# A change to a kernel

A Trainium2 kernel in raw Bass. Each change is traced through the code before it is run; then its result is given, and at the end why.

## The inputs

The reference program's inputs, by name, type and shape:

~~~text
L0_attn_x: float32 [8, 512, 128]
L0_attn_Wq: float32 [128, 128]
L0_attn_bq: float32 [128]
L0_attn_Wk: float32 [128, 128]
L0_attn_bk: float32 [128]
L0_attn_Wv: float32 [128, 128]
L0_attn_bv: float32 [128]
L0_attn_Wo: float32 [128, 128]
L0_attn_bo: float32 [128]
L0_ffn_g1: float32 [128]
L0_ffn_be1: float32 [128]
L0_ffn_mix_w: float32 [128, 128]
L0_ffn_mix_b: float32 [128]
L0_ffn_g2: float32 [128]
L0_ffn_be2: float32 [128]
L0_ffn_router_w: float32 [128, 8]
L0_ffn_w1: float32 [8, 128, 512]
L0_ffn_b1: float32 [8, 512]
L0_ffn_w2: float32 [8, 512, 128]
L0_ffn_b2: float32 [8, 128]
L0_c: float32 [8, 128]
L0_wmod: float32 [128, 768]
L1_attn_phase: float32 [4, 128]
L1_attn_Wq: float32 [128, 512]
L1_attn_bq: float32 [512]
L1_attn_Wk: float32 [128, 512]
L1_attn_bk: float32 [512]
L1_attn_Wv: float32 [128, 512]
L1_attn_bv: float32 [512]
L1_attn_Wo: float32 [512, 128]
L1_attn_bo: float32 [128]
L1_ffn_Wqkv: float32 [6, 128, 3072]
L1_ffn_q_scale: float32 [6, 64]
L1_ffn_k_scale: float32 [6, 64]
L1_ffn_Wo: float32 [6, 1024, 128]
L1_ffn_ln_g: float32 [6, 128]
L1_ffn_ln_b: float32 [6, 128]
L1_ffn_W1: float32 [6, 128, 682]
L1_ffn_b1: float32 [6, 682]
L1_ffn_W2: float32 [6, 341, 128]
L1_ffn_b2: float32 [6, 128]
L1_c: float32 [8, 128]
L1_wmod: float32 [128, 768]
~~~

## The kernel

This version passes the check below. Parts that the changes do not touch are left out, as marked.

~~~python
from contextlib import ExitStack
import numpy as np
import concourse.bass as bass
from concourse import mybir
F32 = mybir.dt.float32
BF16 = mybir.dt.bfloat16
ACT = mybir.ActivationFunctionType
ALU = mybir.AluOpType
AX_X = mybir.AxisListType.X
B, T, D = 8, 512, 128
P = 128
TT = T // P
EPS = 1e-5
BANK = 512
# ... lines 15 to 19 left out
INNER = H2 * HD2
QK_SCALE = 8.0
DI = 341
PADW = WIN + 1
XW = PADW + T
LN_RANGE = 2.0 ** 20
def constants():
# ... lines 27 to 31 left out
    half = HD0 // 2
# ... lines 33 to 61 left out
    scale = (base[None, :] ** power[:, None]).astype(f)
    scale = np.concatenate([scale, scale], 1)
    sign = np.where(np.arange(HD2) < HD2 // 2, -1, 1).astype(f)
    cos, sin = np.cos(ang).astype(f), (np.sin(ang) * sign).astype(f)
    co = np.stack([cos * scale, cos / scale], 1).reshape(TT, P, 2, HD2).transpose(1, 0, 2, 3)
    si = np.stack([sin * scale, sin / scale], 1).reshape(TT, P, 2, HD2).transpose(1, 0, 2, 3)
# ... lines 68 to 83 left out
def prelude(core, A, C):
# ... lines 85 to 91 left out
    S = core
    with ExitStack() as ctx:
# ... lines 94 to 107 left out
        with nc.Block() as block:
            @block.sync
            def _(sp):
# ... lines 111 to 114 left out
                for n, ap in (("L0_attn_bk", S.bq[:, 1:2]), ("L0_attn_bq", S.bq[:, 0:1]), ("L0_attn_bo", S.bo0[:, :])):
# ... lines 116 to 127 left out
            def _(pe):
# ... lines 129 to 139 left out
                pe.matmul(pw[:, 1, 256:258], S.swap0[:, :], S.bq[:, 0:2], start=True, stop=True).then_inc(w_turned, 1)
                pe.wait_ge(silu_t_ready, 1)
                for l in range(2):
                    for j in range(6):
                        at = (l * 6 + j) * B
                        mm = pe.matmul(pm[:, 1, at:at + B], wmod[:, l, P * j:P * j + P], sct[:, l, :],
# ... lines 146 to 155 left out
            def _(act):
# ... lines 157 to 166 left out
                for n in range(B * TT // 4):
                    act.wait_ge(turned, n + 1)
                    act.activation(S.xr[:, n, :], px[:, n % 4, :], ACT.Identity).then_inc(taken, 1)
            @block.vector
            def _(dve):
# ... lines 172 to 174 left out
                dve.tensor_copy(S.w0[:, 0:4, :].rearrange("p n m -> p (n m)"), pw[:, 0, :])
                dve.wait_ge(w_turned, 2)
                dve.tensor_copy(S.w0[:, 4:6, :].rearrange("p n m -> p (n m)"), pw[:, 1, 0:256])
                dve.tensor_copy(S.bq[:, 2:4], pw[:, 1, 256:258])
# ... lines 179 to 197 left out
def norm_stage(core, source, target, scale, shift, batches=B, shifted_from=None):
    nc, S = core.nc, core
# ... lines 200 to 203 left out
    def stage(before):
        with ExitStack() as ctx:
# ... lines 206 to 208 left out
            with nc.Block() as block:
# ... lines 210 to 224 left out
                @block.scalar
                def _(act):
                    act.preload_act_table_set("natural_log_exp_and_others")
                    for n in range(batches + 1):
                        if n < batches:
                            act.wait_ge(centered, before + n + 1)
                            if n >= U:
                                act.wait_ge(done, before + n - U + 1)
                            act.activation(work[:, n % U, :], pc[:, n % U, :], ACT.Square).then_inc(squared, 1)
                        if n:
                            b = n - 1
                            u = b % U
                            act.wait_ge(var_done, before + b + 1)
                            act.activation(work[:, u, :], pv[:, u, :], ACT.Ln, bias=S.eps[:, 0:1]).then_inc(ln_step, 1)
                            act.wait_ge(ln_step, before + b + 1)
                            act.activation(work[:, u, :], work[:, u, :], ACT.Exp, scale=-0.5).then_inc(rstd_ready, 1)
                @block.vector
                def _(dve):
                    if shifted_from is not None:
                        for b in range(batches):
                            dve.tensor_copy(S.h[0:64, b, :], shifted_from[0:64, b, PADW:])
                            dve.tensor_copy(S.h[64:P, b, :], shifted_from[64:P, b, PADW - 1:PADW - 1 + T]).then_inc(S.shifted, 1)
                    for b in range(batches):
                        u = b % U
                        dve.wait_ge(rstd_ready, before + b + 1)
                        dve.tensor_tensor(work[:, u, :], pc[:, u, :], work[:, u, :], ALU.mult).then_inc(scaled, 1)
                        dve.wait_ge(scaled, before + b + 1)
                        dve.tensor_scalar(target(b), work[:, u, :], scale(b), shift(b), ALU.mult, ALU.add).then_inc(done, 1)
    return stage
def attention0(core):
    nc, S = core.nc, core
    names = ("proj_done rope_step q_ready parts_step v_done v_ready rep_done rep_taken score_done max_ready maxt_done "
             "part_step rows_ready gated st_done exp_done pv_done o_ready ot_done onorm_step of_done of_ready y_done "
             "x_ready hs_ready zeroed sel_ready rows_set").split()
    sm = {n: core.sem("a0_" + n) for n in names}
    NS = H0 * TT
    NE = NS // 2
    GH = 4
    NP = 3
    KR = NP * NP * HD0
    NPT = 6
    HH = H0 // 2
    MR = 96
    KM = MR + NP
    with ExitStack() as ctx:
        hs = core.sb(ctx, "a0_hs", [P, T])
        ta, tb = core.sb(ctx, "a0_ta", [P, 2, T]), core.sb(ctx, "a0_tb", [P, 2, T])
        qk = core.sb(ctx, "a0_qk", [P, 2, T])
        rest = core.sb(ctx, "a0_rest", [P, 2, T])
        parts = core.sb(ctx, "a0_parts", [P, NP, 2, T], BF16)
        sel = core.sb(ctx, "a0_sel", [P, 2, NP, H0, KR], BF16)
        qs = core.sb(ctx, "a0_stacked", [P, 2, H0, T], BF16)
        vv = core.sb(ctx, "a0_v", [P, TT, H0, 32])
        mx = core.sb(ctx, "a0_max", [P, 2, TT, HH])
        rem = core.sb(ctx, "a0_rem", [HH, 2, T])
        mid = core.sb(ctx, "a0_mid", [HH, T], BF16)
        mb = core.sb(ctx, "a0_maxparts", [96, T], BF16)
        pt = core.sb(ctx, "a0_probs", [P, NPT, T])
        os_ = core.sb(ctx, "a0_o", [P, 2, T])
        rc = core.sb(ctx, "a0_rsum", [P, TT, GH])
        on = core.sb(ctx, "a0_onorm", [P, TT, P])
        of = core.sb(ctx, "a0_of", [P, T])
        tx = core.sb(ctx, "a0_tx", [P, T])
        ring = core.ps(ctx, "a0_ring", [P, 4, BANK])
        og = core.ps(ctx, "a0_og", [P, 2, BANK])
        t1 = core.ps(ctx, "a0_t1", [P, BANK])
        t2 = core.ps(ctx, "a0_t2", [P, BANK])
        with nc.Block() as block:
            def sequences(eng, one):
                with eng.Fori(0, B - 1) as b:
                    one(b, False)
                one(B - 1, True)
            def head_of(n):
                return n // (GH * TT), n // GH % TT, n % GH
            @block.gpsimd
            def _(pool):
                pool.tensor_copy(hs[:, :], S.h[:, 0, :]).then_inc(sm["hs_ready"], 1)
                pool.memset(vv[:, :, :, :].rearrange("p c h m -> p (c h m)"), 0.0).then_inc(sm["zeroed"], 1)
# ... lines 303 to 308 stand in the diff
            @block.sync
            def _(sp):
                def rows(b, last):
                    for half in range(2):
                        sp.wait_ge(sm["part_step"], b * 12 + 6 * half + 6)
                        if half:
                            sp.wait_ge(sm["rows_ready"], (2 * b + 1) * 16 * NP)
                        for i in range(NP):
                            sp.dma_start(qs[MR + i:MR + i + 1, 0, HH * half:HH * half + HH, :],
                                         mb[32 * i:32 * i + HH, :]).then_inc(sm["rows_ready"], 16)
# ... lines 319 to 324 stand in the diff
                    else:
                        pe.wait_ge(sm["rope_step"], b * 4 + i)
                    pe.matmul(t2[:, :], S.w0[:, (0, 4, 1, 5)[i], :], hs[:, :], start=True, stop=True).then_inc(sm["proj_done"], 1)
                def one(b, last):
                    pe.wait_ge(sm["onorm_step"], b * 8 + 1)
                    for c in range(TT):
                        mm = pe.matmul(t1[:, P * c:P * c + P], hs[:, P * c:P * c + P], S.w0[:, 2, :], start=True, stop=True)
                    mm.then_inc(sm["v_done"], 1)
                    def stack(h):
                        if h == 0:
                            pe.wait_ge(sm["parts_step"], b * 4 + 4)
                            pe.wait_ge(sm["o_ready"], b * 4 + 1)
                        else:
                            pe.wait_ge(sm["rep_taken"], (b * H0 + h) * 2 - 1)
                        for x in range(2):
                            if h and x:
                                pe.wait_ge(sm["rep_taken"], (b * H0 + h) * 2)
                            for i in range(NP):
                                mm = pe.matmul(og[0:KR, x, :], sel[:, x, i, h, :], parts[:, i, x, :], start=(i == 0),
                                               stop=(i == NP - 1))
                            mm.then_inc(sm["rep_done"], 1)
                    def largest(h):
                        pe.wait_ge(sm["rep_taken"], (b * H0 + h) * 2 + 2)
                        for c in range(TT):
                            n = h * TT + c
                            if n >= 4 and n % 2 == 0:
                                pe.wait_ge(sm["max_ready"], b * NE + (n - 4) // 2 + 1)
                            pe.matmul(ring[:, n % 4, :], qs[0:KR, 0, h, P * c:P * c + P], qs[0:KR, 1, h, :], start=True,
                                      stop=True).then_inc(sm["score_done"], 1)
                    pe.wait_ge(sm["exp_done"], b * NE + 1)
                    def turn_maxima(half):
                        pe.wait_ge(sm["max_ready"], b * NE + NE // 2 * (half + 1))
                        if half == 0:
                            pe.wait_ge(sm["x_ready"], b + 1)
                        else:
                            pe.wait_ge(sm["part_step"], b * 12 + 6)
                        for c in range(TT):
                            tr = pe.transpose(t2[0:HH, P * c:P * c + P], mx[:, half, c, :], S.ident[:, :])
                        tr.then_inc(sm["maxt_done"], 1)
                    for h in range(H0 + 1):
                        if h < H0:
                            stack(h)
                        if h:
                            largest(h - 1)
                        if h == HH + 2:
                            turn_maxima(0)
                    turn_maxima(1)
                    def scores(n):
                        g, c, j = head_of(n)
                        if n in (0, NS // 2):
                            pe.wait_ge(sm["rows_ready"], (2 * b + n // (NS // 2) + 1) * 16 * NP)
                        if n >= 4 and n % 2 == 0:
                            pe.wait_ge(sm["exp_done"], b * NE + (n - 4) // 2 + 2)
                        pe.matmul(ring[:, n % 4, :], qs[0:KM, 1, GH * g + j, P * c:P * c + P], qs[0:KM, 0, GH * g + j, :],
                                  start=True, stop=True).then_inc(sm["st_done"], 1)
                    def weighted(n):
                        g, c, j = head_of(n)
                        pe.wait_ge(sm["exp_done"], b * NE + n // 2 + 2)
                        if n == 0:
                            pe.wait_ge(sm["v_ready"], b + 1)
                        if g >= 2 and n % (GH * TT) == 0:
                            pe.wait_ge(sm["o_ready"], b * 4 + g)
                        pe.matmul(og[32 * j:32 * j + 32, g % 2, :], vv[:, c, GH * g + j, :], pt[:, n % NPT, :], start=(c == 0),
                                  stop=(c == TT - 1)).then_inc(sm["pv_done"], 1)
                    def turn_out(g):
                        pe.wait_ge(sm["o_ready"], b * 4 + g + 2)
                        if g:
                            pe.wait_ge(sm["onorm_step"], b * 8 + 2 * g + 1)
                        for c in range(TT):
                            tr = pe.transpose(t1[:, P * c:P * c + P], os_[:, g % 2, P * c:P * c + P], S.ident[:, :])
                        tr.then_inc(sm["ot_done"], 1)
                    LAG = NPT
                    for n in range(0, NS + LAG, 2):
                        if n >= LAG:
                            weighted(n - LAG)
                            weighted(n - LAG + 1)
                        if n < NS:
                            scores(n)
                            scores(n + 1)
                        if n % (GH * TT) == 8 and n > GH * TT:
                            turn_out(n // (GH * TT) - 1)
                        if n == 16:
                            pe.wait_ge(sm["part_step"], b * 12 + 8)
                        if not last and n in (16, 20, 24, 28):
                            project(b + 1, n // 4 - 4)
                    turn_out(3)
                    pe.wait_ge(sm["onorm_step"], b * 8 + 9)
                    if not last:
                        pe.wait_ge(sm["rope_step"], b * 4 + 8)
                    for c in range(TT):
                        tr = pe.transpose(t2[:, P * c:P * c + P], on[:, c, :], S.ident[:, :])
                    tr.then_inc(sm["of_done"], 1)
# ... lines 417 to 425 stand in the diff
                def one(b, last):
                    def copy_out(g):
                        act.wait_ge(sm["pv_done"], b * NS + GH * TT * (g + 1))
                        if g >= 2:
                            act.wait_ge(sm["ot_done"], b * 4 + g - 1)
                        act.activation(os_[:, g % 2, :], og[:, g % 2, :], ACT.Identity).then_inc(sm["o_ready"], 1)
                    for h in range(H0):
                        for x in range(2):
                            act.wait_ge(sm["rep_done"], (b * H0 + h) * 2 + x + 1)
                            act.activation(qs[0:KR, x, h, :], og[0:KR, x, :], ACT.Identity).then_inc(sm["rep_taken"], 1)
                    for m in range(NE):
                        act.wait_ge(sm["st_done"], b * NS + 2 * m + 2)
                        if 2 * m >= NPT:
                            act.wait_ge(sm["pv_done"], b * NS + 2 * m - NPT + 2)
                        s, to = 2 * m % 4, 2 * m % NPT
                        act.activation(pt[:, to:to + 2, :], ring[:, s:s + 2, :], ACT.Exp,
                                       scale=float(HD0) ** -0.5).then_inc(sm["exp_done"], 1)
                        if m % 8 == 3 and m > 8:
                            copy_out(m // 8 - 1)
                    copy_out(3)
                    act.wait_ge(sm["of_done"], b + 1)
                    act.activation(of[:, :], t2[:, :], ACT.Identity).then_inc(sm["of_ready"], 1)
                act.preload_act_table_set("natural_log_exp_and_others")
                act.sem_inc(sm["exp_done"], 1)
                act.sem_inc(sm["o_ready"], 1)
# ... lines 451 to 470 stand in the diff
                    dve.wait_ge(sm["q_ready"], b + 1)
                    dve.tensor_copy(parts[:, 0, :, :], qk[:, :, :]).then_inc(sm["parts_step"], 1)
                    dve.wait_ge(sm["parts_step"], b * 4 + 1)
                    dve.tensor_tensor(rest[:, :, :], qk[:, :, :], parts[:, 0, :, :], ALU.subtract).then_inc(sm["parts_step"], 1)
                    dve.wait_ge(sm["parts_step"], b * 4 + 2)
                    dve.tensor_copy(parts[:, 1, :, :], rest[:, :, :]).then_inc(sm["parts_step"], 1)
                    dve.wait_ge(sm["parts_step"], b * 4 + 3)
                    dve.tensor_tensor(parts[:, 2, :, :], rest[:, :, :], parts[:, 1, :, :], ALU.subtract).then_inc(sm["parts_step"], 1)
                def one(b, last):
                    dve.wait_ge(sm["v_done"], b + 1)
                    dve.tensor_tensor(vv[:, :, :, 0:HD0], t1[:, :].rearrange("p (c h d) -> p c h d", c=TT, h=H0),
                                      S.bv0[:, :].rearrange("p (h d) -> p h d", h=H0).unsqueeze(1).broadcast_to([P, TT, H0, HD0]),
                                      ALU.add).then_inc(sm["v_ready"], 1)
                    def maxima(h):
                        for c in (0, 2):
                            m = h * TT + c
                            dve.wait_ge(sm["score_done"], b * NS + m + 2)
                            dve.tensor_reduce(mx[:, h // HH, c:c + 2, h % HH], ring[:, m % 4:m % 4 + 2, :], AX_X, ALU.max,
                                              negate=True).then_inc(sm["max_ready"], 1)
                    def split_maxima(half):
                        dve.wait_ge(sm["maxt_done"], 2 * b + half + 1)
                        if half:
                            dve.wait_ge(sm["rows_ready"], (2 * b + 1) * 16 * NP)
                        k = b * 12 + 6 * half
                        dve.tensor_copy(mb[0:HH, :], t2[0:HH, :]).then_inc(sm["part_step"], 1)
                        dve.wait_ge(sm["part_step"], k + 1)
                        dve.tensor_tensor(rem[:, 0, :], t2[0:HH, :], mb[0:HH, :], ALU.subtract).then_inc(sm["part_step"], 1)
                        dve.wait_ge(sm["part_step"], k + 2)
                        dve.tensor_copy(mid[:, :], rem[:, 0, :]).then_inc(sm["part_step"], 1)
                        dve.wait_ge(sm["part_step"], k + 3)
                        dve.tensor_copy(mb[32:32 + HH, :], mid[:, :]).then_inc(sm["part_step"], 1)
                        dve.tensor_tensor(rem[:, 1, :], rem[:, 0, :], mid[:, :], ALU.subtract).then_inc(sm["part_step"], 1)
                        dve.wait_ge(sm["part_step"], k + 5)
                        dve.tensor_copy(mb[64:64 + HH, :], rem[:, 1, :]).then_inc(sm["part_step"], 1)
                    for h in range(H0):
                        maxima(h)
                        if h == HH + 2:
# ... lines 508 to 514 stand in the diff
                        dve.reciprocal(rc[:, :, :], t[:, :, :, HD0]).then_inc(sm["onorm_step"], 1)
                        dve.wait_ge(sm["onorm_step"], b * 8 + 2 * g + 2)
                        o = on[:, :, GH * HD0 * g:GH * HD0 * (g + 1)].rearrange("p c (j d) -> p c j d", j=GH)
                        dve.tensor_tensor(o, t[:, :, :, 0:HD0], rc[:, :, :].unsqueeze(3).broadcast_to([P, TT, GH, HD0]),
                                          ALU.mult).then_inc(sm["onorm_step"], 1)
                    dve.wait_ge(sm["y_done"], b + 1)
                    dve.tensor_scalar(tx[:, :], t2[:, :], S.bo0[:, 0:1], S.mod[:, 0, 2, bass.ds(b, 1)], ALU.add,
                                      ALU.mult).then_inc(sm["gated"], 1)
                    dve.wait_ge(sm["gated"], b + 1)
                    dve.tensor_tensor(S.xr[:, b, :], S.xr[:, b, :], tx[:, :], ALU.add).then_inc(sm["x_ready"], 1)
                dve.sem_inc(sm["onorm_step"], 1)
                dve.sem_inc(sm["x_ready"], 1)
                dve.memset(sel[:, :, :, :, :].rearrange("p x i h m -> p (x i h m)"), 0.0).then_inc(sm["sel_ready"], 1)
                dve.wait_ge(sm["sel_ready"], 1)
                heads = S.identb[:, :].rearrange("p (h d) -> p h d", h=H0).unsqueeze(2).broadcast_to([P, H0, NP, HD0])
                for i in range(NP):
                    for x in range(2):
# ... lines 532 to 538 stand in the diff
    nc, S = core.nc, core
    loaded, mixed, step, done = core.sem("mix_loaded"), core.sem("mix_done"), core.sem("mix_step"), core.sem("mix_added")
    with ExitStack() as ctx:
        w = core.sb(ctx, "mix_w", [P, P])
        bias = core.sb(ctx, "mix_b", [P, 1])
        tmp = core.sb(ctx, "mix_tmp", [P, 4, T])
        pm = core.ps(ctx, "mix_ps", [P, 4, BANK])
        with nc.Block() as block:
            @block.sync
            def _(sp):
                sp.dma_start(w[:, :], A["L0_ffn_mix_w"]).then_inc(loaded, 16)
                sp.dma_start(bias[:, :], column(A["L0_ffn_mix_b"])).then_inc(loaded, 16)
            @block.tensor
            def _(pe):
                pe.wait_ge(loaded, 32)
                for b in range(B):
                    if b >= 4:
                        pe.wait_ge(step, b - 3)
                    pe.matmul(pm[:, b % 4, :], w[:, :], S.xa[:, b, PADW:], start=True, stop=True).then_inc(mixed, 1)
            @block.vector
            def _(dve):
                dve.wait_ge(loaded, 32)
                for b in range(B):
                    dve.wait_ge(mixed, b + 1)
                    dve.scalar_tensor_tensor(out=tmp[:, b % 4, :], in0=pm[:, b % 4, :], scalar=bias[:, 0:1],
                                             in1=S.xa[:, b, PADW:], op0=ALU.add, op1=ALU.add).then_inc(step, 1)
                    dve.wait_ge(step, b + 1)
                    dve.tensor_tensor(S.h[:, b, :], S.h[:, b, :], tmp[:, b % 4, :], ALU.add).then_inc(done, 1)
def router_stage(core, A, comb, b1t, b2t):
    nc, S = core.nc, core
    loaded = core.sem("rt_loaded")
    logits, biases, step = core.sem("rt_logits"), core.sem("rt_biases"), core.sem("rt_step")
    exp_done, turned, taken = core.sem("rt_exp"), core.sem("rt_turned"), core.sem("rt_taken")
    zeroed = core.sem("rt_zeroed")
    N = B * TT
    with ExitStack() as ctx:
        w = core.sb(ctx, "rt_w", [P, E0])
        b1 = core.sb(ctx, "rt_b1", [4 * E0, P])
        b2 = core.sb(ctx, "rt_b2", [E0, P])
        low = core.sb(ctx, "rt_lower", [P, E0 * E0])
        pr = core.sb(ctx, "rt_probs", [P, N, E0])
        mx, sm = core.sb(ctx, "rt_max", [P, N]), core.sb(ctx, "rt_sum", [P, N])
        gt, eq = core.sb(ctx, "rt_gt", [P, N, E0 * E0]), core.sb(ctx, "rt_eq", [P, N, E0 * E0])
        rank = core.sb(ctx, "rt_rank", [P, N, E0])
        part = core.sb(ctx, "rt_part", [P, 2, N, E0], BF16)
        parts = core.sb(ctx, "rt_parts", [P, N, 96])
        pl = core.ps(ctx, "rt_pl", [P, BANK])
        pb = core.ps(ctx, "rt_pb", [P, BANK])
        pt = core.ps(ctx, "rt_pt", [P, 4, BANK])
        with nc.Block() as block:
            @block.sync
            def _(sp):
                sp.dma_start(w[:, :], A["L0_ffn_router_w"]).then_inc(loaded, 16)
                sp.dma_start(b1[:, :], A["L0_ffn_b1"].rearrange("e (c p) -> (e c) p", p=P)).then_inc(loaded, 16)
                sp.dma_start(b2[:, :], A["L0_ffn_b2"]).then_inc(loaded, 16)
                sp.dma_start(low[:, :], A["lower"]).then_inc(loaded, 16)
            @block.tensor
            def _(pe):
                pe.wait_ge(loaded, 64)
                for n in range(N):
                    b, c = n // TT, n % TT
                    mm = pe.matmul(pl[:, E0 * n:E0 * n + E0], S.xa[:, b, PADW + P * c:PADW + P * c + P], w[:, :],
                                   start=True, stop=True)
                mm.then_inc(logits, 1)
                pe.transpose(pb[:, 0:32], b1[:, :], S.ident[0:32, 0:32])
                pe.transpose(pb[:, 32:40], b2[:, :], S.ident[0:8, 0:8]).then_inc(biases, 1)
                pe.wait_ge(step, 19)
                for b in range(B):
                    if b >= 4:
                        pe.wait_ge(taken, b - 3)
                    for c in range(TT):
                        tr = pe.transpose(pt[0:96, b % 4, P * c:P * c + P], parts[:, TT * b + c, :], S.ident[:, :])
                    tr.then_inc(turned, 1)
            @block.scalar
            def _(act):
                act.preload_act_table_set("natural_log_exp_and_others")
                act.wait_ge(step, 2)
                act.activation(pr[:, :, :], pr[:, :, :], ACT.Exp).then_inc(exp_done, 1)
                for b in range(B):
                    act.wait_ge(turned, b + 1)
                    act.activation(comb[:, b, :], pt[0:96, b % 4, :], ACT.Identity).then_inc(taken, 1)
            @block.gpsimd
            def _(pool):
                pool.memset(parts[:, :, :], 0.0).then_inc(zeroed, 1)
            @block.vector
            def _(dve):
# ... lines 625 to 655 left out
                dve.wait_ge(zeroed, 1)
# ... lines 657 to 666 left out
def experts_stage(core, comb, w1, w2, b1t, b2t):
    nc, S = core.nc, core
    FC = F0 // P
    NH = E0 * FC
    sm = {n: core.sem("ex_" + n) for n in "h_done h_ready y_done c_done c_ready y_ready acc_ready x_ready".split()}
    with ExitStack() as ctx:
        hs = core.sb(ctx, "ex_hs", [P, 2 * FC, T])
# ... lines 674 to 677 left out
        py = core.ps(ctx, "ex_py", [P, 2, BANK])
        pc = core.ps(ctx, "ex_pc", [P, 2, BANK])
        with nc.Block() as block:
            @block.tensor
            def _(pe):
                pe.wait_ge(S.experts_loaded, 32)
                with pe.Fori(0, B) as b:
# ... lines 685 to 693 left out
                    def down(e):
                        pe.wait_ge(sm["y_ready"], b * E0 + e + 1)
                        for f in range(FC):
                            n = e * FC + f
                            pe.wait_ge(sm["h_ready"], b * NH + n + 5)
                            mm = pe.matmul(py[:, e % 2, :], w2[:, e, f, :], hs[:, n % (2 * FC), :], start=(f == 0),
# ... lines 700 to 707 left out
            def _(act):
# ... lines 709 to 711 left out
                with act.Fori(0, B) as b:
                    for e in range(E0):
                        act.wait_ge(sm["y_done"], b * E0 + e + 1)
                        for f in range(FC):
                            n = e * FC + f
                            act.wait_ge(sm["h_done"], b * NH + n + 1)
                            act.activation(hs[:, n % (2 * FC), :], ph[:, n % 4, :], ACT.Silu,
# ... lines 719 to 721 left out
                        act.activation(cs[:, e % 2, :], pc[:, e % 2, :], ACT.Identity).then_inc(sm["c_ready"], 1)
# ... lines 723 to 749 left out
    nc, S = core.nc, core
# ... lines 751 to 756 left out
        S.experts_loaded, gains = core.sem("experts_loaded"), core.sem("gains_loaded")
# ... lines 758 to 774 left out
def attention1(core, A, C):
    nc, S = core.nc, core
    sm = {n: core.sem("a1_" + n) for n in ("loaded loaded_cast trig_step trig_ready sin_done hs_ready proj_done act_ready dve_ready s_done v_done "
# ... lines 778 to 786 left out
    with ExitStack() as ctx:
# ... lines 788 to 799 left out
        hs = core.sb(ctx, "a1_hs", [P, T])
# ... lines 801 to 805 left out
        at = core.sb(ctx, "a1_pt", [P, 2, 4, P])
# ... lines 807 to 809 left out
        ring = core.ps(ctx, "a1_ring", [P, 4, BANK])
        ps = core.ps(ctx, "a1_s", [P, 2, BANK])
        po = core.ps(ctx, "a1_po", [P, BANK])
        py = core.ps(ctx, "a1_py", [P, BANK])
        with nc.Block() as block:
# ... lines 815 to 829 left out
            def _(pool):
                pool.dma_start(mask[:, :], C["mask1"]).then_inc(sm["loaded_cast"], 16)
                pool.wait_ge(sm["loaded_cast"], 16)
                with pool.Fori(0, B) as b:
                    pool.wait_ge(sm["v_done"], b * NG + 1)
                    pool.tensor_copy(hs[:, :], S.h[:, b, :]).then_inc(sm["hs_ready"], 1)
# ... lines 836 to 842 left out
            def _(pe):
# ... lines 844 to 847 left out
                with pe.Fori(0, B) as b:
                    pe.wait_ge(sm["hs_ready"], b + 1)
                    for n in range(2 * H1):
# ... lines 851 to 858 left out
                        pe.matmul(ring[:, 2 * k + h % 2, :], w[:, HD1 * h:HD1 * h + HD1], hs[:, :], start=True,
                                  stop=True).then_inc(sm["proj_done"], 1)
                    def scores(g):
# ... lines 862 to 876 left out
                        for h in range(H1):
                            for i in range(4):
                                at_ = TB * (4 * g + i)
                                mm = pe.matmul(ring[TB * h:TB * h + TB, g % 2, P * i:P * i + P], hs[:, at_:at_ + TB],
                                               wv[:, HD1 * h:HD1 * h + HD1], start=True, stop=True)
                        mm.then_inc(sm["v_done"], 1)
                    def turn(g):
# ... lines 884 to 886 left out
                        for i in range(4):
                            tr = pe.transpose(ring[:, 2 + g % 2, P * i:P * i + P], pn[:, g % 2, i, :], S.ident[:, :])
                        tr.then_inc(sm["t_done"], 1)
                    def weighted(g):
# ... lines 891 to 893 left out
                        for i in range(4):
                            mm = pe.matmul(po[:, P * i:P * i + P], vs[:, g % 2, i, :], at[:, g % 2, i, :], start=True, stop=True)
# ... lines 896 to 910 left out
            def _(act):
# ... lines 912 to 916 left out
                with act.Fori(0, B) as b:
                    for h in range(H1):
                        act.wait_ge(sm["proj_done"], b * 2 * H1 + 2 * h + 1)
                        if h == 0:
                            act.wait_ge(sm["s_done"], b * NG + 1)
                        for part in range(2):
                            act.activation(qp[:, part, :, h, :], ring[:, h % 2, :].rearrange("p (n t) -> p n t", t=TB),
                                           ACT.Identity, bias=tbias[:, part, h:h + 1],
                                           scale=trig[:, part, h:h + 1]).then_inc(sm["act_ready"], 1)
                    for s in range(NG + 1):
                        if s < NG:
                            act.wait_ge(sm["sub_ready"], b * NG + s + 3)
                            act.activation(pr[:, s % 2, :, :], pr[:, s % 2, :, :], ACT.Exp, scale=SCALE).then_inc(sm["exp_done"], 1)
                        if s:
# ... lines 931 to 933 left out
                            act.activation(at[:, g % 2, :, :].rearrange("p n m -> p (n m)"), ring[:, 2 + g % 2, :],
                                           ACT.Identity).then_inc(sm["t_ready"], 1)
            @block.vector
            def _(dve):
# ... lines 938 to 970 left out
                with dve.Fori(0, B) as b:
                    for h in range(H1):
                        dve.wait_ge(sm["proj_done"], b * 2 * H1 + 2 * h + 2)
                        for part in range(2):
                            dve.tensor_scalar(kp[:, part, :, h, :], ring[:, 2 + h % 2, :].rearrange("p (n t) -> p n t", t=TB),
                                              bqk[:, 1, h:h + 1], trig[:, part, h:h + 1], ALU.add,
                                              ALU.mult).then_inc(sm["dve_ready"], 1)
                    for s in range(NG + 2):
                        if s < NG:
# ... lines 980 to 990 left out
                            dve.tensor_tensor(vs[:, i, :, :], ring[:, i, :].rearrange("p (n m) -> p n m", m=HD1),
# ... lines 992 to 1011 left out
class LocalAttention:
    NAMES = ("proj_done sq_ready ss_ready ssmax_ready ln_step rn_ready cos_ready sin_ready add_ready qkn_ready "
             "turn_done q_taken k_taken s_done max_ready sub_ready exp_ready sum_ready rsum_ready pn_ready "
             "v_done v_taken tail_ready pt_done pt_taken o_done o_taken y_done x_ready table_step table_ready").split()
    def __init__(self, core, ctx):
        self.core = core
        self.sm = {n: core.sem("la_" + n) for n in self.NAMES}
# ... lines 1019 to 1029 left out
        self.sq, self.t1, self.t2 = (self.work[:, i, :, :] for i in range(3))
# ... lines 1031 to 1042 left out
    def setup(self, A, C):
        nc, S, sm = self.core.nc, self.core, self.sm
        loaded, cast, ready = S.sem("la_tables"), S.sem("la_masks"), S.sem("la_zeroed")
        with nc.Block() as block:
# ... lines 1047 to 1063 left out
            def _(dve):
# ... lines 1065 to 1068 left out
                for n in ("proj_done", "s_done", "pt_done", "o_done", "y_done", "pt_taken", "x_ready", "sin_ready", "ssmax_ready",
                          "rn_ready", "pn_ready", "turn_done"):
                    dve.sem_inc(sm[n], 4)
    def layer(self, layer, weights_count, src, dst, load_next):
        nc, S, sm = self.core.nc, self.core, self.sm
# ... lines 1074 to 1084 left out
        with ExitStack() as ctx:
            pa = S.ps(ctx, "la_pa", [P, 4, BANK])
            ring = S.ps(ctx, "la_ring", [P, 4, BANK])
            with nc.Block() as block:
                @block.tensor
                def _(pe):
                    def project(n, b, i, k):
                        if k == 0:
                            pe.wait_ge(me.xs_ready[i], 32 * (layer * B + b) + 32)
                            pe.wait_ge(sm["x_ready"], G(n) + 1)
                        pe.wait_ge(sm["sin_ready"], 2 * G(n - 1) + k + 1 + 4)
                        for half in range(2):
                            at = INNER * k + BANK * half
                            mm = pe.matmul(pa[:, 2 * k + half, :], me.xs[:, i, :], me.wqkv[:, at:at + BANK], start=True, stop=True)
                        mm.then_inc(sm["proj_done"], 1)
                    def turn(n, steady):
                        for u in range(4):
# ... lines 1102 to 1109 left out
                            for j in range(4):
                                at = (u % 2) * BANK + P * j
                                tr = pe.transpose(ring[:, u, P * j:P * j + P], me.qkn[:, u // 2, at:at + P], S.ident[:, :])
                            tr.then_inc(sm["turn_done"], 1)
                    def score(n, i, half):
                        s = i % 2
                        for u in half:
# ... lines 1117 to 1119 left out
                            pe.matmul(ring[:, u, :], S.identb[:, :], me.mask[:, first, :, :].rearrange("p n m -> p (n m)"),
                                      start=True, stop=False, skip_group_check=True)
                            for w in (2 * u, 2 * u + 1):
                                r = 64 * (w % 2)
                                for p in range(NPAIR):
                                    mm = pe.matmul(ring[r:r + 64, u, 64 * p:64 * p + 64], me.qb[:, p, w, :],
# ... lines 1126 to 1128 left out
                    def values(n, i, follows):
                        for x in range(2):
# ... lines 1131 to 1134 left out
                            at = 2 * INNER + BANK * x
                            pe.matmul(ring[:, 2 + x, :], me.xs[:, i, :], me.wqkv[:, at:at + BANK], start=True,
                                      stop=True).then_inc(sm["v_done"], 1)
                    def turn_weights(n):
                        for u in range(2):
                            pe.wait_ge(sm["v_taken"], 2 * G(n) + u + 1)
                            pe.wait_ge(sm["pn_ready"], 2 * G(n) + u + 1 + 4)
                            for j in range(NPAIR // 2):
                                tr = pe.transpose(ring[:, 2 + u, P * j:P * j + P],
                                                  me.pn[:, u, 2 * j:2 * j + 2, :].rearrange("p a k -> p (a k)"), S.ident[:, :])
                            tr.then_inc(sm["pt_done"], 1)
                    def weigh(n, i, follows, more3):
                        pe.wait_ge(sm["tail_ready"], 16 * G(n) + 16)
                        for half in range(2):
                            if follows:
                                pe.wait_ge(sm["sub_ready"], 2 * G(n + 1) + half + 1)
                            for u in range(2):
                                v = me.vs[:, i % 2, :, :] if u else me.vf[:, :, :]
                                pe.wait_ge(sm["pt_taken"], 4 * G(n) + 2 * u + 2 + 4)
                                for h in range(2):
                                    for p in range(4 * half, 4 * half + 4):
                                        at, a = 64 * (2 * (p % 4) + h), P * (p % 4)
                                        o = ring[64 * h:64 * h + 64, half, :]
                                        mm = pe.matmul(o[:, a + 64 * u:a + 64 * u + 64], v[:, half, at:at + 64],
# ... lines 1159 to 1170 left out
                    def before():
                        pe.wait_ge(S.weights_a, weights_count)
                        for n in range(3):
                            project(n, 0, n, 0)
                            project(n, 0, n, 1)
# ... lines 1176 to 1178 left out
                    def step(n, b, i, more4, more3, more2, more1):
# ... lines 1180 to 1182 left out
                        if more3:
                            project(*ahead, 0)
# ... lines 1185 to 1190 left out
                        if more3:
                            project(*ahead, 1)
# ... lines 1193 to 1195 left out
                def _(sp):
                    def shift(b, i):
                        for half in range(2):
                            r, at = slice(64 * half, 64 * half + 64), PADW + P * i - half
                            sp.dma_start(me.xs[r, i, :], src[r, b, at:at + P]).then_inc(me.xs_ready[i], 16)
# ... lines 1201 to 1213 left out
                def _(pool):
                    def add_parts(n):
                        for k in range(2):
                            pool.wait_ge(sm["cos_ready"], 2 * G(n) + k + 1 + 2)
                            pool.wait_ge(sm["sin_ready"], 2 * G(n) + k + 1 + 4)
                            pool.tensor_tensor(me.t1[:, k, :], me.t1[:, k, :], me.t2[:, k, :], ALU.add).then_inc(sm["add_ready"], 1)
                    def scale(n, parts):
# ... lines 1221 to 1235 left out
                    def before():
                        add_parts(0)
                        scale(0, (0, 1))
                        add_parts(1)
                        scale(1, (0, 1))
                        add_parts(2)
                    def step(n, b, i, more4, more3, more2, more1):
                        if more2:
                            scale(n + 2, (0,))
                        normalize(n)
                        if more2:
                            scale(n + 2, (1,))
# ... lines 1248 to 1251 left out
                def _(act):
                    def squares(n, k):
                        act.wait_ge(sm["proj_done"], 2 * G(n) + k + 1 + 4)
# ... lines 1255 to 1257 left out
                    def inverse_norms(n, k):
                        act.wait_ge(sm["ssmax_ready"], 2 * G(n) + k + 1 + 4)
                        act.wait_ge(sm["qkn_ready"], 2 * G(n) + k - 1 + 2)
                        act.activation(me.rn[:, k, :], me.ss[:, k, :], ACT.Ln, scale=LN_RANGE).then_inc(sm["ln_step"], 1)
                        act.wait_ge(sm["ln_step"], 2 * G(n) + k + 1)
                        act.activation(me.rn[:, k, :], me.rn[:, k, :], ACT.Exp, scale=-0.5,
                                       bias=S.half_range[:, 0:1]).then_inc(sm["rn_ready"], 1)
                    def take_q(n):
                        for u in range(2):
                            act.wait_ge(sm["turn_done"], 4 * G(n) + u + 1 + 4)
                            act.wait_ge(sm["s_done"], 2 * G(n) + 4)
                            for half in range(2):
                                r = slice(64 * half, 64 * half + 64)
                                act.activation(me.qb[r, 4 * u:4 * u + 4, :, WIN * half:WIN * half + WIN],
                                               ring[r, u, :].rearrange("p (a w t) -> p a w t", a=4, w=NW),
                                               ACT.Identity).then_inc(sm["q_taken"], 1)
                    def exps(n):
                        for u in range(2):
                            act.wait_ge(sm["sub_ready"], 2 * G(n) + u + 1)
                            act.activation(me.pr[:, u, :, :], me.pr[:, u, :, :], ACT.Exp, scale=QK_SCALE).then_inc(sm["exp_ready"], 1)
                    def take_v(n, i):
                        for x in range(2):
                            act.wait_ge(sm["v_done"], 2 * G(n) + x + 1)
                            act.wait_ge(sm["o_done"], 2 * G(n) + 4)
                            act.activation(me.vs[:, i % 2, x, :], ring[:, 2 + x, :], ACT.Identity)
                            act.activation(me.vf[0:64, x, :], ring[0:64, 2 + x, :], ACT.Identity).then_inc(sm["v_taken"], 1)
                    def take_turned_weights(n):
                        for u in range(2):
                            act.wait_ge(sm["pt_done"], 2 * G(n) + u + 1 + 4)
                            turned = ring[:, 2 + u, :].rearrange("p (j w h t) -> p j w h t", j=4, w=2, h=2)
                            for parity in range(2):
                                at = 64 * parity
                                if u == 0:
                                    moves = ((me.pb[96:P, 0, :, parity, :, 0:WIN], at, 32, 0),
                                             (me.pb[0:32, 0, :, parity, :, 0:WIN], at + 32, 32, 0),
                                             (me.pb[0:64, 0, :, parity, :, WIN:], at, 64, 1))
                                else:
                                    moves = ((me.pb[32:64, 1, :, parity, :, 0:WIN], at, 32, 0),
                                             (me.pb[64:96, 1, :, parity, :, 0:WIN], at + 32, 32, 0),
                                             (me.pb[64:P, 1, :, parity, :, WIN:], at, 64, 1))
                                for to, row, rows, w in moves:
                                    ins = act.activation(to, turned[row:row + rows, :, w, :, :], ACT.Identity)
                                ins.then_inc(sm["pt_taken"], 1)
                    def take_weighted(n):
                        for half in range(2):
                            act.wait_ge(sm["o_done"], 2 * G(n) + half + 1 + 4)
                            act.wait_ge(sm["y_done"], G(n) + 4)
                            act.activation(me.os[:, 4 * half:4 * half + 4, :].rearrange("p a t -> p (a t)"), ring[:, half, :],
                                           ACT.Identity).then_inc(sm["o_taken"], 1)
# ... lines 1307 to 1333 left out
                def _(dve):
# ... lines 1335 to 1353 left out
                    def rope(n, i, k):
# ... lines 1355 to 1361 left out
                        t2 = me.t2[:, k, :].rearrange("p (h d) -> p h d", h=H2)
                        for half in range(2):
                            to, other = slice(hd * half, hd * half + hd), slice(hd * (1 - half), hd * (1 - half) + hd)
                            ins = dve.tensor_tensor(t2[:, :, to], raw[:, :, other],
                                                    me.cs[:, 1, i, k, to].unsqueeze(1).broadcast_to([P, H2, hd]), ALU.mult)
                        ins.then_inc(sm["sin_ready"], 1)
                    def take_k(n, i):
                        s = i % 2
                        for u in range(2):
                            dve.wait_ge(sm["turn_done"], 4 * G(n) + 2 + u + 1 + 4)
                            bank = ring[:, 2 + u, :].rearrange("p (a t) -> p a t", a=4)
                            dve.tensor_copy(me.kt[:, s, 4 * u:4 * u + 4, WIN:], bank)
                            dve.tensor_copy(me.kt[:, 1 - s, 4 * u:4 * u + 4, 0:WIN], bank[:, :, P - WIN:]).then_inc(sm["k_taken"], 1)
                    def softmax(n, u):
                        dve.wait_ge(sm["s_done"], 2 * G(n) + u + 1 + 4)
                        sc = ring[:, u, :].rearrange("p (a k) -> p a k", a=NPAIR)
# ... lines 1378 to 1388 left out
                    def add_x(n, b, i):
                        dve.wait_ge(sm["y_done"], G(n) + 1 + 4)
                        at = slice(PADW + P * i, PADW + P * i + P)
                        dve.tensor_tensor(dst[:, b, at], pa[:, 0, 0:P], src[:, b, at], ALU.add).then_inc(sm["x_ready"], 1)
# ... lines 1393 to 1422 left out
def ffn_layer(core, F, layer, src, dst):
    nc, S, sm = core.nc, core, F.sm
    NC = 3
    sizes = [P, P, DI - 2 * P]
    with ExitStack() as ctx:
        pa = core.ps(ctx, "ff_pa", [P, NC, BANK])
        pg = core.ps(ctx, "ff_pg", [P, NC, BANK])
        py = core.ps(ctx, "ff_py", [P, 2, BANK])
        with nc.Block() as block:
# ... lines 1432 to 1438 left out
            def _(pe):
                def one(b, u):
# ... lines 1441 to 1448 left out
                    for c in range(NC):
                        pe.wait_ge(sm["h_ready"], NC * G(b) + c + 4)
                        mm = pe.matmul(py[:, u, :], F.w2[0:sizes[c], c, :], F.hs[0:sizes[c], u, c, :], start=(c == 0),
# ... lines 1452 to 1465 left out
            def _(dve):
                def one(b, u):
                    dve.wait_ge(sm["y_done"], G(b) + 1)
                    for c in range(NC):
                        dve.wait_ge(sm["a_done"], NC * G(b) + c + 1)
                        dve.wait_ge(sm["gelu_ready"], NC * G(b) + c + 4)
                        dve.scalar_tensor_tensor(out=F.hs[0:sizes[c], u, c, :], in0=pa[0:sizes[c], c, :],
# ... lines 1473 to 1478 left out
class FeedForward:
    def __init__(self, core, ctx, work):
        self.sm = {n: core.sem("ff_" + n) for n in "gate_done a_done gelu_ready h_ready y_done x_ready".split()}
# ... lines 1482 to 1485 left out
        self.hs = flat[:, 0:6 * T].rearrange("p (u c t) -> p u c t", u=2, c=3)
        self.gl = flat[:, 6 * T:9 * T].rearrange("p (c t) -> p c t", c=3)
def local_layers(core, A, C, upto):
    nc, S = core.nc, core
    S.weights_a, S.weights_f, S.shifted = core.sem("weights_a"), core.sem("weights_f"), core.sem("shifted")
# ... lines 1491 to 1540 left out
def program(nc, A, C, out, upto=99):
    with ExitStack() as ctx:
        nc.disable_value_cache = True
        S = Core(nc, ctx)
        S.xr = S.sb(ctx, "xr", [P, B, T])
        S.h = S.sb(ctx, "h", [P, B, T])
        S.xa = S.sb(ctx, "xa", [P, B, XW])
        S.xb = S.sb(ctx, "xb", [P, B, XW])
        S.ident, S.mean, S.center = (S.sb(ctx, n, [P, P]) for n in ("ident", "mean", "center"))
        S.identb = S.sb(ctx, "identb", [P, P], BF16)
        S.mod = S.sb(ctx, "mod", [P, 2, 6, B])
        S.eps = S.sb(ctx, "eps", [P, 1])
        S.half_range = S.sb(ctx, "half_range", [P, 1])
        l0 = ctx.enter_context(ExitStack())
        S.cos0, S.sin0 = (S.sb(l0, n, [P, T]) for n in ("cos0", "sin0"))
        S.swap0 = S.sb(l0, "swap0", [P, P])
        S.pick = S.sb(l0, "pick", [P, E0, P], BF16)
        S.bq = S.sb(l0, "bq", [P, 4])
        S.bo0 = S.sb(l0, "bo0", [P, 1])
        S.bv0 = S.sb(l0, "bv0", [P, P])
        S.w0 = S.sb(l0, "w0", [P, 6, P])
        S.norms = 0
        S.norm_sems = [S.sem("norm_" + n) for n in ("centered", "squared", "var", "ln", "rstd", "scaled", "done")]
        S.constants_set = S.sem("constants_set")
# ... lines 1565 to 1586 left out
        store(S, out, S.h if upto in (1, 3, 5) else S.xr)
def store(core, out, src):
    nc, S = core.nc, core
    turned, taken, stored = core.sem("out_turned"), core.sem("out_taken"), core.sem("out_stored")
    with ExitStack() as ctx:
        px = core.ps(ctx, "out_px", [P, 4, BANK])
        xt = core.sb(ctx, "out_tokens", [P, B, T])
        with nc.Block() as block:
# ... lines 1595 to 1603 left out
            def _(act):
                for n in range(B):
                    act.wait_ge(turned, n + 1)
                    act.activation(xt[:, n, :], px[:, n % 4, :], ACT.Identity).then_inc(taken, 1)
# ... lines 1608 to 1637 left out
~~~

## The check

Each version is built for the chip and then run in the instruction-level simulator with its race detector on. The run must end, and the outputs must be finite and agree with the reference within bounds. A version can fail by a data race, a semaphore race, a deadlock, NaN or inf, wrong values, a read of memory that it has not written, or a refusal by the build. The simulator fills memory that was never written with NaN and refuses most reads of bytes that still belong to an earlier tile.

## Change 1, to the kernel above

~~~diff
--- before.py
+++ after.py
@@ -303,6 +303,7 @@
                 pool.wait_ge(sm["zeroed"], 1)
                 pool.memset(vv[:, :, :, HD0:HD0 + 1], 1.0).then_inc(sm["zeroed"], 1)
                 pool.wait_ge(sm["zeroed"], 2)
+                pool.memset(qs[64:MR, 1, :, :].rearrange("p h t -> p (h t)"), 0.0).then_inc(sm["zeroed"], 1)
                 with pool.Fori(0, B - 1) as b:
                     pool.wait_ge(sm["v_done"], b + 1)
                     pool.tensor_copy(hs[:, :], S.h[:, b + 1, :]).then_inc(sm["hs_ready"], 1)
@@ -319,6 +320,10 @@
                 sequences(sp, rows)
             @block.tensor
             def _(pe):
+                def project_first(i):
+                    if i == 0:
+                        pe.wait_ge(sm["hs_ready"], 1)
+                    pe.matmul(ring[:, i, :], S.w0[:, (0, 4, 1, 5)[i], :], hs[:, :], start=True, stop=True).then_inc(sm["proj_done"], 1)
                 def project(b, i):
                     if i == 0:
                         pe.wait_ge(sm["hs_ready"], b + 1)
@@ -417,9 +422,10 @@
                     pe.wait_ge(sm["of_ready"], b + 1)
                     pe.matmul(t2[:, :], S.w0[:, 3, :], of[:, :], start=True, stop=True).then_inc(sm["y_done"], 1)
                 for i in range(4):
-                    project(0, i)
+                    project_first(i)
                 pe.wait_ge(sm["sel_ready"], 7)
-                pe.wait_ge(sm["rows_set"], 3)
+                pe.wait_ge(sm["rows_set"], 2)
+                pe.wait_ge(sm["zeroed"], 3)
                 sequences(pe, one)
             @block.scalar
             def _(act):
@@ -451,20 +457,19 @@
                 finite = S.identb[64:P, 0:1].broadcast_to([P - 64, H0 * T])
                 act.activation(qs[64:P, 0, :, :].rearrange("p h t -> p (h t)"), finite, ACT.Identity,
                                scale=0.0).then_inc(sm["rows_set"], 1)
-                act.activation(qs[64:MR, 1, :, :].rearrange("p h t -> p (h t)"), finite[0:MR - 64], ACT.Identity,
-                               scale=0.0).then_inc(sm["rows_set"], 1)
                 act.activation(qs[MR:KM, 1, :, :].rearrange("p h t -> p (h t)"), finite[MR - 64:KM - 64], ACT.Exp,
                                scale=0.0).then_inc(sm["rows_set"], 1)
-                act.wait_ge(sm["rows_set"], 3)
+                act.wait_ge(sm["rows_set"], 2)
+                act.wait_ge(sm["zeroed"], 3)
                 sequences(act, one)
             @block.vector
             def _(dve):
-                def prepare(b):
+                def prepare(b, banks):
                     for i in range(2):
                         for half, (table, out) in enumerate(((S.cos0, ta), (S.sin0, tb))):
                             dve.wait_ge(sm["proj_done"], b * 4 + 2 * i + half + 1)
                             at = 2 * half + i
-                            dve.scalar_tensor_tensor(out=out[:, i, :], in0=t2[:, :], scalar=S.bq[:, at:at + 1], in1=table[:, :],
+                            dve.scalar_tensor_tensor(out=out[:, i, :], in0=banks[2 * i + half], scalar=S.bq[:, at:at + 1], in1=table[:, :],
                                                      op0=ALU.add, op1=ALU.mult).then_inc(sm["rope_step"], 1)
                     dve.wait_ge(sm["rope_step"], b * 4 + 4)
                     dve.tensor_tensor(qk[:, :, :], ta[:, :, :], tb[:, :, :], ALU.add).then_inc(sm["q_ready"], 1)
@@ -508,7 +513,7 @@
                             split_maxima(0)
                     split_maxima(1)
                     if not last:
-                        prepare(b + 1)
+                        prepare(b + 1, [t2[:, :]] * 4)
                     for g in range(4):
                         dve.wait_ge(sm["ot_done"], b * 4 + g + 1)
                         t = t1[:, :].rearrange("p (c j m) -> p c j m", c=TT, j=GH)
@@ -532,7 +537,7 @@
                         block_rows = sel[:, x, i, :, :].rearrange("p h (a c d) -> p h a c d", a=NP, c=NP)
                         rows = block_rows[:, :, i, :, :] if x == 0 else block_rows[:, :, :, i, :]
                         dve.tensor_copy(rows, heads).then_inc(sm["sel_ready"], 1)
-                prepare(0)
+                prepare(0, [ring[:, i, :] for i in range(4)])
                 dve.wait_ge(sm["zeroed"], 2)
                 sequences(dve, one)
 def mix_stage(core, A):
~~~

### Trace

1. The diff, in order.
   - Pool gains a memset of `qs[64:MR, 1]` with an increment of `zeroed`.
   - Tensor gains `project_first(i)`, which writes `ring[:, i, :]`, waits `hs_ready` once and increments `proj_done`.
   - The startup loop calls it in place of `project(0, i)`. The wait on `rows_set` goes from 3 to 2, and a wait for `zeroed` 3 is added.
   - Scalar loses the write of `qs[64:MR, 1]`, waits `rows_set` 2 and `zeroed` 3.
   - Vector's `prepare` takes a list `banks` and reads `banks[2 * i + half]`. Later calls pass `[t2[:, :]] * 4`, the first passes the four ring banks.

2. Sizes. `head_of` divides by `GH * TT` = 16 and the group loop runs g = 0..3, so NS = 64 and H0 = 16. With 128 columns split over `(h d)`, HD0 = 8. Then KR = 72, HH = 8, NE = 32, MR = 96, KM = 99. These fit `a0_maxparts` with rows 32 * i to 32 * i + 8, and `qs` with 128 rows.

3. Is the new memset legal? It covers partitions 64..95, plane 1, 16 * 512 = 8192 bf16 elements in one contiguous run per partition, in SBUF. The Trainium skill's GPSIMD page lists memset among that engine's operations and bars only PSUM. The start partition 64 and count 32 are the ones Scalar's removed write used. `h t` is contiguous in `qs`, so the rearrange holds.

4. Are all rows that the matmuls read still written? Plane 0 rows 64..127 come from Scalar's first write. Plane 1 rows 64..95 now come from Pool, rows 96..98 from Scalar's `ACT.Exp` with `scale=0.0`, value 1. Rows 0..71 of both planes come per head from the copies of `og[0:KR, x, :]`. `scores` reads rows 0..98: 0..71 data, 72..95 zero in both planes, 96..98 the maxima times one. The identity times 0.0 that was written before is also zero, so the values are the same.

5. Could Pool's memset land after Scalar's head copies and erase rows 64..71 of plane 1? Those copies are `act.activation(qs[0:KR, x, h, :], ...)` inside `one`. Before `sequences(act, one)` stands `act.wait_ge(sm["zeroed"], 3)`. The third increment rides on the new memset itself, so it fires on completion. The overwrite is ordered after it. Tensor also waits for `zeroed` 3 before its first read of `qs`.

6. Does the count 3 arise uniquely? Pool: vv memset gives 1, `wait_ge(zeroed, 1)`, ones memset gives 2, `wait_ge(zeroed, 2)`, new memset gives 3. Each is issued only once the previous has been seen, so no wait can be met by another increment. Vector's `dve.wait_ge(sm["zeroed"], 2)` still covers both vv writes; the increment to 3 cannot precede value 2. No other printed line uses this semaphore.

7. `rows_set`: two producers remain on Scalar, plane 0 and the ones rows. Waits are 2 on Scalar and 2 on Tensor, and the final total is 2. Both must be complete for either wait. The DMA into `qs[96.., 0]` is behind `part_step`, which follows `maxt_done` from Tensor, which came after Tensor's wait for 2. Disjoint bytes otherwise: the Pool memset stops at row 95, the ones rows start at 96, and the plane 0 write is another plane. Those may overlap in time harmlessly.

8. The new Pool instruction and its neighbours. Ahead of it is the vv memset, behind it the loop's `hs` copy after `v_done` b + 1. Neither touches `qs`. Could the later `hs` copy overwrite what `project_first` still reads? `v_done` 1 is raised by the last of four matmuls issued after the first projections; the skill's tensor page states that matmuls start and complete in program order. The reads are over.

9. Startup projections by hand. i = 0 waits `hs_ready` 1, writes ring bank 0 with `w0` index 0, `proj_done` 1. i = 1: bank 1, index 4, count 2. i = 2: bank 2, index 1, count 3. i = 3: bank 3, index 5, count 4. Vector: (i, half) = (0,0) waits 1 and reads bank 0 with cos0; (0,1) waits 2, bank 1, sin0; (1,0) waits 3, bank 2; (1,1) waits 4, bank 3. Weight, bias column `2 * half + i` and table pair as in the `t2` form. In Vector's reads `out`, `in0` and `in1` are each [128, 512], with only one PSUM input per instruction.

10. The dropped `rope_step` waits protected the single bank `t2`. Now Tensor may write bank 1 while Vector reads bank 0. The skill's PSUM page makes a collision a matter of the same bank and quadrant; 512 fp32 values fill exactly one 2 KiB bank, so the four outputs are in four banks. Each is written once before its read.

11. When is ring written next? `largest(0)`, at h = 1 in `one(0)`, writes bank 0. Before it, `stack(0)` waited `parts_step` 4. Vector reaches that only after waiting `rope_step` 4 (all four bank reads complete), then `q_ready` 1, then the parts chain. So every ring read precedes the overwrite. The v matmuls at the top of `one` go to `t1`, the stack to `og`; neither touches ring.

12. Counts carried into the loop. `rope_step` stands at 4 and `proj_done` at 4 after startup, as before. `project(1, 0)` at n = 16 waits `hs_ready` 2 and `part_step` 8, the second being the last read of `t2` by `split_maxima(1)` at b = 0. `project(1, 1)` waits `rope_step` 5, the first read in `prepare(1, ...)`. Middle trip b = 3: `project(4, 3)` waits 19, given by `prepare(4)` reading `t2`. At b = 6 `project(7, 3)` waits 31; the last trip projects nothing.

13. First use of `t2` is now `turn_maxima(0)` in b = 0, guarded by the seeded `x_ready` 1 and by nothing that needs an old projection, since none is there. Its transposes cover all of `t2[0:8]` before `split_maxima` reads exactly those rows.

14. Circular waits? Startup Tensor needs `hs_ready`, `sel_ready` 7 (1 + 6, raised before `prepare(0)`), `rows_set` 2 and `zeroed` 3. Pool's three memsets wait only on Pool itself. Vector's `prepare(0)` needs only the four projections. Nothing closes a cycle. No buffer is added.

15. Forecast: no fault found. The riskiest new accesses are Pool's write of rows 64..71 of plane 1 against Scalar's head copies, closed by `act.wait_ge(sm["zeroed"], 3)`, and the borrowed ring banks, closed by `pe.wait_ge(sm["parts_step"], b * 4 + 4)`. The version should pass.

Verdict before the run: it passes the check (chance of passing: 95 in 100).

### Result

The version passed the check.

## Why change 1 passed

A near version failed with a data race:

~~~text
RaceCondition: Serialization hazard (Pool instruction with Q7 core 4 writing SBUF partitions 64-79 then Pool instruction with Q7 core 0 writing SBUF partitions 64-79): the earlier instruction is Pool instruction #11 and engine Pool is only synchronized with Pool instructions through #10 when the current instruction issues; two Q7 cores both reading, or both writing, the same 16 SBUF partitions at the same time can corrupt data and hang the Pool engine (seen on trn2 hardware). Make the Pool engine wait for the earlier instruction's completion before it issues the current one.
Earlier instruction:
[cut]
~~~

From that version to this one:

~~~diff
--- before.py
+++ after.py
@@ -303,4 +303,5 @@
                 pool.wait_ge(sm["zeroed"], 1)
                 pool.memset(vv[:, :, :, HD0:HD0 + 1], 1.0).then_inc(sm["zeroed"], 1)
+                pool.wait_ge(sm["zeroed"], 2)
                 pool.memset(qs[64:MR, 1, :, :].rearrange("p h t -> p (h t)"), 0.0).then_inc(sm["zeroed"], 1)
                 with pool.Fori(0, B - 1) as b:
~~~

The easiest break is on Pool, between two writes that share no bytes. The memset of `vv[:, :, :, HD0:HD0 + 1]` starts at partition 0, so Q7 core 4 writes partitions 64-79. The new memset of `qs[64:MR, 1, :, :]` starts at 64, so core 0 writes those same partitions, and core 1 takes 80-95, which core 5 had. The message states the rule: two Q7 cores must not both write the same 16 partitions at once. The Trainium skill's GPSIMD page adds that consecutive Pool instructions are no barrier between cores.

`pool.wait_ge(sm["zeroed"], 2)` holds the new memset until the ones memset has completed. The near version lacks only that line. Its message names core 4 then core 0 on partitions 64-79, with Pool synchronized only through #10. The earlier instruction's text is cut, so #11 is likely the ones memset.

On the other side, the loop's `hs` copy starts at partition 0 again. It waits for `v_done`, which Tensor raises only after `pe.wait_ge(sm["zeroed"], 3)`, so the new memset is complete.

The borrowed ring banks hold too: Tensor's `parts_step` wait follows all four `rope_step` reads.

The trace in hindsight. The outcome was forecast rightly, but the riskiest place was not seen. Steps 5, 9, 10 and 11 close the `qs` overwrite and the ring reuse soundly.

Step 6 lists the Pool wait for 2 only as part of counting `zeroed`. Step 8 compares buffers ("Neither touches `qs`"), which is true but does not test which Q7 cores serve partitions 64-95 after the start partition moves from 0 to 64. Its `v_done` link would also have closed the later side.

Step 6 is false in "No other printed line uses this semaphore": Tensor and Scalar each wait for 3 on it, as step 5 says. The other counts recompute correctly.

Step 2 infers H0 and HD0, whose definitions are not printed. The result shows no hazard reported on Pool or in the ring banks; it proves nothing about the chip.

To carry over. When a Pool instruction is added whose operand starts at another partition than its Pool neighbours', map the Q7 cores from each start partition and check that a completion wait separates instructions in which different cores write the same 16 partitions, even in unrelated buffers.
